# Row one-hots built per visit in an eight-slot ring on the Vector engine, packed visit table, and a permanent slot for the split node features

A Trainium2 kernel in raw Bass, reviewed for correctness before it was run.

## The reference

~~~python
import numpy as np
import jax
import jax.numpy as jnp
def _softmax(x, axis=-1):
    return jax.nn.softmax(x, axis=axis)
def _gelu(x):
    return jax.nn.gelu(x, approximate=True)
def _silu(x):
    return jax.nn.silu(x)
def _sigmoid(x):
    return jax.nn.sigmoid(x)
def _layernorm(x, axis=-1, eps=1e-05):
    m = jnp.mean(x, axis=axis, keepdims=True)
    v = jnp.var(x, axis=axis, keepdims=True)
    return (x - m) / jnp.sqrt(v + eps)
def _scatter_add(tgt, idx, src, axis=0):
    return tgt.at[idx].add(src)
def _segment_sum(src, seg, n):
    return jax.ops.segment_sum(src, seg, n)
kernel_name = 'mk_gnn_resnorm_d1_gnn_r8_daa57a'
def setup_inputs(seed: int=0):
    np.random.seed(seed)
    _w = jnp.asarray
    def _rec_inputs():
        import jax
        import jax.numpy as jnp
        _gk = jax.random.key(seed)
        x = -0.0001126 + 1 * jax.random.normal(jax.random.fold_in(_gk, 1), (1250, 768), jnp.float32)
        _s = jax.random.randint(jax.random.fold_in(_gk, 2), (10000,), 0, 1250, jnp.int32)
        _d = jax.random.randint(jax.random.fold_in(_gk, 3), (10000,), 0, 1250, jnp.int32)
        _loop = jnp.arange(1250, dtype=jnp.int32)
        src = jnp.concatenate([_s, _d, _loop])
        dst = jnp.concatenate([_d, _s, _loop])
        _o = jnp.argsort(dst, stable=True)
        src = src[_o]
        dst = dst[_o]
        edge_type_3 = jax.random.randint(jax.random.fold_in(_gk, 12), (21250,), 0, 3, jnp.int32)
        node_type_3 = jax.random.randint(jax.random.fold_in(_gk, 13), (1250,), 0, 3, jnp.int32)
        return (x, src, dst, edge_type_3, node_type_3)
    x, src, dst, edge_type_3, node_type_3 = _rec_inputs()
    def _L0_gnn_setup():
        import jax, jax.numpy as jnp
        import numpy as np
        NUM_NODES = 1250
        NUM_EDGES = 20000
        IN_CH = 768
        TYPE_DIM = 128
        HID = 768
        OUT = 768
        NUM_REL = 3
        NUM_NODE_TYPE = 3
        def _glorot(key, shape):
            fan_in, fan_out = (shape[-2], shape[-1])
            lim = (6.0 / (fan_in + fan_out)) ** 0.5
            return jax.random.uniform(key, shape, jnp.float32, -lim, lim)
        def rgcn_conv(h, src, dst, edge_type, w_rel, w_root, bias):
            num_nodes = h.shape[0]
            xw = jnp.einsum('nd,rde->rne', h, w_rel)
            msg = xw[edge_type, src]
            onehot = jax.nn.one_hot(edge_type, NUM_REL, dtype=h.dtype)
            count = jax.ops.segment_sum(onehot, dst, num_segments=num_nodes)
            inv = jnp.where(count > 0, 1.0 / jnp.maximum(count, 1.0), 0.0)
            msg = msg * inv[dst, edge_type][:, None]
            agg = jax.ops.segment_sum(msg, dst, num_segments=num_nodes)
            return agg + h @ w_root + bias
        key = jax.random.key(seed)
        ks = jax.random.split(key, 16)
        d1 = IN_CH + TYPE_DIM
        inp = {'x': jax.random.normal(ks[0], (NUM_NODES, IN_CH), jnp.float32), 'node_type': jax.random.randint(ks[1], (NUM_NODES,), 0, NUM_NODE_TYPE, jnp.int32), 'edge_index': jax.random.randint(ks[2], (2, NUM_EDGES), 0, NUM_NODES, jnp.int32), 'edge_type': jax.random.randint(ks[3], (NUM_EDGES,), 0, NUM_REL, jnp.int32), 'node_emb': jax.random.normal(ks[4], (NUM_NODE_TYPE, TYPE_DIM), jnp.float32), 'w_rel1': _glorot(ks[5], (NUM_REL, d1, d1)), 'w_root1': _glorot(ks[6], (d1, d1)), 'b1': jnp.zeros((d1,), jnp.float32), 'w_rel2': _glorot(ks[7], (NUM_REL, d1, HID)), 'w_root2': _glorot(ks[8], (d1, HID)), 'b2': jnp.zeros((HID,), jnp.float32), 'w_rel3': _glorot(ks[9], (NUM_REL, HID, OUT)), 'w_root3': _glorot(ks[10], (HID, OUT)), 'b3': jnp.zeros((OUT,), jnp.float32)}
        return inp
    _L0_gnn_all = _L0_gnn_setup()
    _L0_gnn_in = {k: v for k, v in _L0_gnn_all.items() if k in ('node_emb', 'w_rel1', 'w_root1', 'b1', 'w_rel2', 'w_root2', 'b2', 'w_rel3', 'w_root3', 'b3')}
    del _L0_gnn_all
    return {'x': x, 'src': src, 'dst': dst, 'edge_type_3': edge_type_3, 'node_type_3': node_type_3, 'L0_gnn_node_emb': _L0_gnn_in['node_emb'], 'L0_gnn_w_rel1': _L0_gnn_in['w_rel1'], 'L0_gnn_w_root1': _L0_gnn_in['w_root1'], 'L0_gnn_b1': _L0_gnn_in['b1'], 'L0_gnn_w_rel2': _L0_gnn_in['w_rel2'], 'L0_gnn_w_root2': _L0_gnn_in['w_root2'], 'L0_gnn_b2': _L0_gnn_in['b2'], 'L0_gnn_w_rel3': _L0_gnn_in['w_rel3'], 'L0_gnn_w_root3': _L0_gnn_in['w_root3'], 'L0_gnn_b3': _L0_gnn_in['b3']}
def reference(x, src, dst, edge_type_3, node_type_3, L0_gnn_node_emb, L0_gnn_w_rel1, L0_gnn_w_root1, L0_gnn_b1, L0_gnn_w_rel2, L0_gnn_w_root2, L0_gnn_b2, L0_gnn_w_rel3, L0_gnn_w_root3, L0_gnn_b3):
    import jax
    import jax.numpy as jnp
    def _L0_gnn_ref(x, node_type, edge_index, edge_type, node_emb, w_rel1, w_root1, b1, w_rel2, w_root2, b2, w_rel3, w_root3, b3):
        import jax, jax.numpy as jnp
        import numpy as np
        NUM_NODES = 1250
        NUM_EDGES = 20000
        IN_CH = 768
        TYPE_DIM = 128
        HID = 768
        OUT = 768
        NUM_REL = 3
        NUM_NODE_TYPE = 3
        def _glorot(key, shape):
            fan_in, fan_out = (shape[-2], shape[-1])
            lim = (6.0 / (fan_in + fan_out)) ** 0.5
            return jax.random.uniform(key, shape, jnp.float32, -lim, lim)
        def rgcn_conv(h, src, dst, edge_type, w_rel, w_root, bias):
            num_nodes = h.shape[0]
            xw = jnp.einsum('nd,rde->rne', h, w_rel)
            msg = xw[edge_type, src]
            onehot = jax.nn.one_hot(edge_type, NUM_REL, dtype=h.dtype)
            count = jax.ops.segment_sum(onehot, dst, num_segments=num_nodes)
            inv = jnp.where(count > 0, 1.0 / jnp.maximum(count, 1.0), 0.0)
            msg = msg * inv[dst, edge_type][:, None]
            agg = jax.ops.segment_sum(msg, dst, num_segments=num_nodes)
            return agg + h @ w_root + bias
        src, dst = (edge_index[0], edge_index[1])
        h = jnp.concatenate([x, node_emb[node_type]], axis=-1)
        h = jax.nn.relu(rgcn_conv(h, src, dst, edge_type, w_rel1, w_root1, b1))
        h = jax.nn.relu(rgcn_conv(h, src, dst, edge_type, w_rel2, w_root2, b2))
        h = jax.nn.relu(rgcn_conv(h, src, dst, edge_type, w_rel3, w_root3, b3))
        return h
    edge_index = jnp.stack([src, dst])
    x = _layernorm(x + _L0_gnn_ref(x, node_type_3, edge_index, edge_type_3, L0_gnn_node_emb, L0_gnn_w_rel1, L0_gnn_w_root1, L0_gnn_b1, L0_gnn_w_rel2, L0_gnn_w_root2, L0_gnn_b2, L0_gnn_w_rel3, L0_gnn_w_root3, L0_gnn_b3), axis=-1)
    return x
_drawn_inputs = setup_inputs
def setup_inputs(seed=0):
    import zlib
    import numpy as np
    out = dict(_drawn_inputs(seed))
    spreads = {'L0_gnn_b1': (0.0, 0.1), 'L0_gnn_b2': (0.0, 0.1), 'L0_gnn_b3': (0.0, 0.1)}
    factors = {}
    for name, (base, spread) in spreads.items():
        noise = np.random.default_rng([zlib.crc32(name.encode()), seed]).standard_normal(out[name].shape)
        drawn = base * np.exp(spread * noise) if base else spread * noise
        out[name] = jnp.asarray(drawn.astype(out[name].dtype))
    for name, factor in factors.items():
        out[name] = (out[name] * factor).astype(out[name].dtype)
    return out
~~~

## The kernel before

This version passed the check below.

Parts that the change does not touch are left out, as marked.

~~~python
from contextlib import ExitStack
import concourse.bass as bass
from concourse import mybir
P = 128
N = 1250
E = 21250
NREL = 3
DX = 768
DT = 128
NTYPE = 3
D1 = DX + DT
EPS = 1e-5
TK = 125
NT = N // TK
NB = 3
BW = 418
NP = NB * BW
CH = 128
NCH = -(-E // CH) + 1
WIN = 28
NW = -(-N // WIN)
NWP = NW * WIN
DW = NREL * WIN
TH = NT // 2
HW = TH * DW
ONEHOTS = 4
HEAD = 3
MINV = HEAD + 2
RG_BITS = 5
RG = 1 << RG_BITS
BANK = 512
K = [DX // P, D1 // P, DX // P]
KROOT = [K[0] + 1, K[1], K[2]]
OC = [D1 // P, DX // P, DX // P]
NL = 3
KMAX = 7
HALVES = 2
PIECES = (NREL + 1) * HALVES
WSLOTS = 4
KH = 4
F32 = mybir.dt.float32
F32R = mybir.dt.float32r
F16 = mybir.dt.float16
I32 = mybir.dt.int32
ALU = mybir.AluOpType
ACT = mybir.ActivationFunctionType
AX = mybir.AxisListType
def piece_chunks(layer, p):
    r, half = divmod(p, HALVES)
    k = KROOT[layer] if r == NREL else K[layer]
    mid = -(-k // 2)
    return (0, mid) if half == 0 else (mid, k)
def agg_base(layer, b):
    return sum(NB * NREL * K[x] for x in range(layer)) + b * NREL * K[layer]
def root_base(layer, b):
    return sum(NB * K[x] for x in range(layer)) + b * K[layer]
def out_base(layer, b):
    return sum(NB * OC[x] for x in range(layer)) + b * OC[layer]
def prep_base(layer):
    return sum(K[x] for x in range(layer))
def c_load_index(layer, b, r):
    return (layer * NB + b) * NREL + r
def c_slot(b, r):
    return (b * NREL + r) % 2
def c_loads_of_slot(layer, b, r):
    per_layer = [sum(c_slot(x, y) == s for x in range(NB) for y in range(NREL)) for s in range(2)]
    s = c_slot(b, r)
    return layer * per_layer[s] + sum(
        c_slot(x, y) == s for x in range(NB) for y in range(NREL) if (x, y) <= (b, r)
    )
def piece_dmas(layer, p):
    return 2 if layer == 0 and p == PIECES - 1 else 1
def w_loaded_value(layer, b, p):
    s = p % WSLOTS
    per = [16 * sum(piece_dmas(x, q) for q in range(s, PIECES, WSLOTS)) for x in range(NL)]
    before = sum(NB * OC[x] * per[x] for x in range(layer)) + b * OC[layer] * per[layer]
    within = 16 * sum(piece_dmas(layer, q) for q in range(s, p + 1, WSLOTS))
    return before + within, per[layer]
def build(nc, xT, x, src_cols, key_dst_cols, type_cols, dst_rows, node_cols, node_row, embT,
          w_emb, weights, biasT, out):
    with ExitStack() as ctx:
        def sb(name, shape, dt, stack=ctx):
            return stack.enter_context(nc.sbuf_tensor(name, shape, dt))
        def sem(name):
            return ctx.enter_context(nc.semaphore(name))
        def dram(name, shape, dt):
            return nc.dram_tensor(name, shape, dt).ap()
        counts_dram = dram("counts_dram", (NB, NREL, TK, NT, BW), F16)
        ew_dram = dram("ew_dram", (OC[0], P, P), F32)
        h_dram = [dram(f"h{layer + 1}T_dram", (OC[layer], P, NP), F32) for layer in range(NL)]
        hin = [xT, h_dram[0], h_dram[1]]
        cbuf = sb("count_slots", [P, 2, NT, BW], F16)
        invc = sb("inv_count", [P, NREL, NP], F32)
        ident = sb("ident", [P, P], F32)
        bias = sb("bias", [P, sum(OC)], F32)
        unscale = sb("unscale", [P, NL, KMAX], F32)
        scale = sb("scale", [P, 1], F32)
        hmax = sb("hmax", [P, 1], F32)
        hexp = sb("hexp", [P, 1], I32)
        eps = sb("eps", [P, 1], F32)
        stats = sb("ln_stats", [P, 12], F32)
        mean_var = sb("ln_mean_var", [P, 2], F32)
        std = sb("ln_std_dev", [P, 2], F32)
        type_node = sb("type_node", [P, NT, 32], F16)
        type_row = sb("type_row", [P, NP], F16)
        ones16 = sb("ones16", [P, P], F16)
        xbuf1 = sb("x_chunk", [P, NP], F32)
        xbufs = [cbuf[:, 1].rearrange("p t n -> p (t n)").bitcast(F32)[:, 0:NP], xbuf1[:, :]]
        bctx = ExitStack()
        row1h = sb("row_onehot", [P, NCH, TK], F16, bctx)
        csb = sb("counts", [P, NT, NREL, NWP], F16, bctx)
        col1h = sb("col_onehot", [P, ONEHOTS, NT * DW], F16, bctx)
        iota_row = sb("iota_row", [P, TK], F16, bctx)
        iota_col = sb("iota_col", [P, NT * DW], F16, bctx)
        win_no = sb("win_no", [P, NW + 1], F32, bctx)
        e_int = sb("e_int", [P, 3, NCH], I32, bctx)
        e_tile = sb("e_tile", [P, NCH], F32, bctx)
        e_row = sb("e_row", [P, NCH], F32, bctx)
        e_win = sb("e_win", [P, NCH], F32, bctx)
        e_col = sb("e_col", [P, NCH], F32, bctx)
        win_col = sb("win_col", [P, 2, NCH], F32, bctx)
        HC = NCH // 2
        dst_int = sb("dst_int", [HC, 2, CH], I32, bctx)
        dst_lim = sb("dst_lim", [HC, 4], F32, bctx)
        lim_diag = sb("lim_diag", [HC, 4, HC], F32, bctx)
        ones32 = sb("ones32", [P, P], F32, bctx)
        lims = sb("lims", [NW, 4 * HC], F32, bctx)
        w_start = sb("w_start", [NW, 2], F32, bctx)
        hit = sb("hit", [NW, 2, NCH], F32, bctx)
        ch_up = sb("ch_up", [NW, NCH], F32, bctx)
        ch_down = sb("ch_down", [NW, NCH], F32, bctx)
        ends = sb("ends", [NW, 4], F32, bctx)
        before = sb("before", [NW, NW], F32, bctx)
        visits = sb("visits", [1, 3 * NW], I32, bctx)
        node_int = sb("node_int", [P, NT], I32, bctx)
        node_f = sb("node_f", [P, NT], F32, bctx)
        iota_t = sb("iota_t", [P, 32], F32, bctx)
        row_int = sb("row_int", [P, N], I32, bctx)
        row_id = sb("row_id", [P, 1], F32, bctx)
        emb_sb = sb("emb_sb", [P, 32], F32, bctx)
        wemb_sb = sb("wemb_sb", [P, NREL + 1, D1], F32, bctx)
        ew_sb = sb("ew_sb", [P, D1], F32, bctx)
        bctx.close()
        hp = sb("h_parts", [P, 2, NT, KMAX * P], F16)
        gt = sb("g_parts", [P, (NREL + 1) * KMAX, 2, BW], F32R)
        wraw = sb("w_raw", [P, WSLOTS, KH * P], F32)
        wp = sb("w_parts", [P, WSLOTS, 2, KH * P], F32R)
        gtmp = sb("g_tmp", [P, 2, BW], F32)
        cmax = sb("count_max", [P, BW], F32)
        etmp = sb("emb_tmp", [P, BW], F32)
        rraw = sb("root_raw", [P, 2, BW], F32)
        ho = sb("h_out", [P, 2, BW], F32)
        ln = hp[:, :, :, :].rearrange("p a t d -> p (a t d)").bitcast(F32)
        ln_z = ln[:, 0:OC[2] * TK]
        LX, LY, LSLOT = 0, DX, 2 * DX
        def ln_part(t, at, width):
            return ln[0:TK, bass.ds((t & 1) * LSLOT + DX + at, width)]
        ps = ctx.enter_context(nc.psum_tensor("ps", [P, 8, BANK], F32))
        psf = ps[:, :, :].rearrange("p b n -> p (b n)")
        edges_in = sem("edges_in")
        rows_in = sem("rows_in")
        types_in = sem("types_in")
        emb_in = sem("emb_in")
        bias_in = sem("bias_in")
        const_made = sem("const_made")
        zeroed = sem("zeroed")
        edge_cols = sem("edge_cols")
        limits = sem("limits")
        lim_mm = sem("lim_mm")
        ranges = sem("ranges")
        range_mm = sem("range_mm")
        table = sem("table")
        row_diff = sem("row_diff")
        row_steps = sem("row_steps")
        win_cols = sem("win_cols")
        col_made = sem("col_made")
        onehot_used = sem("onehot_used")
        window_mm = sem("window_mm")
        window_out = sem("window_out")
        counts_stored = [sem(f"counts_stored{b}") for b in range(NB)]
        degree_mm = sem("degree_mm")
        inv_steps = sem("inv_steps")
        types_made = sem("types_made")
        type_row_made = sem("type_row_made")
        ew_mm = sem("ew_mm")
        ew_out = sem("ew_out")
# ... lines 187 to 209 left out
        w_used = sem("w_used")
        out_relu = sem("out_relu")
        h_stored = sem("h_stored")
        ln_loaded = sem("ln_loaded")
        ln_turned = sem("ln_turned")
        ln_steps = sem("ln_steps")
        ln_var = sem("ln_var")
        ln_std = sem("ln_std")
        ln_done = sem("ln_done")
        out_stored = sem("out_stored")
        FREE2 = 2
        LN_STEPS = 4
        E_ROW_STEPS = 3
        def visits_of(eng, w):
            return (eng.value_load(visits[0:1, bass.ds(w, 1)], min_val=0, max_val=NCH - MINV),
                    eng.value_load(visits[0:1, bass.ds(w + NW, 1)], min_val=MINV, max_val=NCH),
                    eng.value_load(visits[0:1, bass.ds(w + 2 * NW, 1)], min_val=0,
                                   max_val=NW * NCH))
        def chunk_of(first, i):
            return (first + i).with_bounds(min_val=0, max_val=NCH - 1)
        def wait_build_done(eng):
            for b in range(NB):
                eng.wait_ge(counts_stored[b], 16 * NREL)
            eng.wait_ge(ew_stored, 16)
            eng.wait_ge(types_made, 1 + NT)
            eng.wait_ge(type_row_made, 1)
        def wait_counts_used(eng, layer, b, r):
            eng.wait_ge(agg_mm, agg_base(layer, b) + (r + 1) * K[layer])
            if layer == 0:
                eng.wait_ge(emb_mm, b * NREL + r + 1)
        NLN0 = OC[2]
        block = ctx.enter_context(nc.Block())
        @block.sync
        def _(sp):
# ... lines 244 to 253 left out
            sp.dma_start(emb_sb[:, 0:NTYPE], embT).then_inc(emb_in, 16)
            sp.dma_start(bias[:, :], biasT).then_inc(bias_in, 16)
            def load_first_x(c):
                sp.wait_ge(turned, c - 1)
# ... lines 258 to 262 left out
            for b in range(NB):
                last = min(-(-(b + 1) * BW // WIN), NW)
                sp.wait_ge(window_out, FREE2 + last)
                for r in range(NREL):
# ... lines 267 to 322 left out
        def _(pool):
            pool.sem_inc(g_lo, FREE2)
            pool.sem_inc(root_lo, FREE2)
            pool.iota(iota_row[:, :], [[1, TK]], base=0, channel_multiplier=0,
                      allow_small_or_imprecise_dtypes=True).then_inc(const_made, 1)
            pool.iota(iota_col[:, :], [[1, NT * DW]], base=1, channel_multiplier=0,
                      allow_small_or_imprecise_dtypes=True).then_inc(const_made, 1)
            pool.iota(win_no[:, :], [[1, NW + 1]], base=0, channel_multiplier=0,
                      allow_small_or_imprecise_dtypes=True).then_inc(const_made, 1)
            pool.iota(w_start[:, 0:1], [[0, 1]], base=0, channel_multiplier=WIN,
                      allow_small_or_imprecise_dtypes=True).then_inc(const_made, 1)
            pool.iota(w_start[:, 1:2], [[0, 1]], base=WIN - 1, channel_multiplier=WIN,
                      allow_small_or_imprecise_dtypes=True).then_inc(const_made, 1)
            pool.iota(ch_up[:, :], [[1, NCH]], base=1, channel_multiplier=0,
                      allow_small_or_imprecise_dtypes=True).then_inc(const_made, 1)
            pool.iota(ch_down[:, :], [[-1, NCH]], base=NCH, channel_multiplier=0,
                      allow_small_or_imprecise_dtypes=True).then_inc(const_made, 1)
            pool.iota(iota_t[:, :], [[1, 32]], base=0, channel_multiplier=0,
                      allow_small_or_imprecise_dtypes=True).then_inc(const_made, 1)
            pool.iota(row_id[:, :], [[0, 1]], base=-96, channel_multiplier=1,
                      allow_small_or_imprecise_dtypes=True).then_inc(const_made, 1)
            pool.memset(ones32[:, :], 1.0).then_inc(const_made, 1)
            pool.memset(ones16[:, :], 1.0).then_inc(const_made, 1)
# ... lines 346 to 348 left out
            pool.affine_select(out=ident[:, :], in_=ones32[:, :], pattern=[[-1, P]], base=0,
                               compare_op=ALU.is_equal, fill=0.0, channel_multiplier=1)\
                .then_inc(const_made, 1)
            pool.affine_select(out=before[:, :], in_=ones32[0:NW, 0:NW], pattern=[[1, NW]], base=0,
                               compare_op=ALU.is_gt, fill=0.0, channel_multiplier=-1)\
                .then_inc(const_made, 1)
            def load_x(layer, c):
                n = prep_base(layer) - K[0] + c
                if n:
                    pool.wait_ge(x_loaded, n * 16)
                pool.dma_start(xbufs[0], hin[layer][c])\
                    .then_inc(x_loaded, 16)
            pool.wait_ge(edge_cols, E_ROW_STEPS)
            for g in range(0, NCH, RG):
                n = min(RG, NCH - g)
                pool.tensor_tensor(row1h[:, g:g + n, :],
                                   iota_row[:, :].unsqueeze(1).to_broadcast([P, n, TK]),
                                   e_row[:, g:g + n].unsqueeze(2).to_broadcast([P, n, TK]),
                                   ALU.subtract).then_inc(row_diff, 1)
            pool.wait_ge(types_in, 32)
            pool.tensor_copy(node_f[0:TK, :], node_int[0:TK, :]).then_inc(types_made, 1)
            pool.wait_ge(types_made, 1)
            for t in range(NT):
                pool.tensor_scalar(type_node[0:TK, t, :], iota_t[0:TK, :], node_f[0:TK, t:t + 1],
                                   None, ALU.is_equal).then_inc(types_made, 1)
            def low(layer, base, idx, tmp, at, hi_sem, hi_value, lo_sem):
                pool.wait_ge(hi_sem, hi_value)
                pool.tensor_tensor(gt[:, bass.ds(at, 1), 1, :].rearrange("p a n -> p (a n)"), tmp,
                                   gt[:, bass.ds(at, 1), 0, :].rearrange("p a n -> p (a n)")
                                   .bitcast(F32), ALU.subtract).then_inc(lo_sem, 1)
            for layer in range(NL):
                kk = K[layer]
# ... lines 381 to 420 left out
        def _(act):
            act.sem_inc(window_out, FREE2)
            act.sem_inc(out_relu, FREE2)
            act.sem_inc(out_stored, 16)
            act.sem_inc(h_stored, 16)
            def scale_x(n, xbuf=xbufs[0]):
                act.wait_ge(scale_steps, 4 * (n + 1))
                act.activation(xbuf[:, 0:N], xbuf[:, 0:N], ACT.Copy, scale=scale[:, 0:1])\
                   .then_inc(x_scaled, 1)
            def high_x(n, c):
                act.wait_ge(turned, n + 1)
                act.activation(hp[0:TK, 0, :, bass.ds(c * P, P)],
                               psf[0:TK, 4 * BANK:4 * BANK + NT * P]
                               .rearrange("p (t d) -> p t d", t=NT), ACT.Copy).then_inc(hp_hi, 1)
            def row_onehots(group):
                g = group * RG
                n = min(RG, NCH - g)
                rows = row1h[:, g:g + n, :]
                act.wait_ge(row_diff, group + 1)
                act.activation(rows, rows, ACT.Square).then_inc(row_steps, 1)
                act.wait_ge(row_steps, 2 * group + 1)
                act.activation(rows, rows, ACT.Relu, bias=1.0, scale=-1.0).then_inc(row_steps, 1)
            scale_x(0, xbufs[0])
            act.wait_ge(ew_mm, 1)
            act.activation(ew_sb[:, :].rearrange("p (a n) -> p a n", a=2),
                           ps[:, 2:4, 0:D1 // 2], ACT.Copy).then_inc(ew_out, 1)
            act.wait_ge(ew_out, 1)
            act.dma_start(ew_dram.rearrange("c p j -> p c j"),
                          ew_sb[:, :].rearrange("p (c j) -> p c j", c=OC[0])).then_inc(ew_stored, 16)
            for group in range(-(-NCH // RG)):
                row_onehots(group)
            with act.Fori(0, NW) as w:
                act.wait_ge(window_mm, w + 1)
                s = w & 1
                win = bass.ds(w * WIN, WIN)
                for half in range(2):
                    last = act.activation(csb[0:TK, half * TH:(half + 1) * TH, :, win],
                                          psf[0:TK, bass.ds(s * (2 * BANK) + half * BANK, HW)]
                                          .rearrange("p (t r j) -> p t r j", t=TH, r=NREL), ACT.Copy)
                last.then_inc(window_out, 1)
            high_x(0, 0)
            scale_x(1, xbufs[1])
            act.wait_ge(bias_in, 16)
# ... lines 464 to 467 left out
            def w_high(layer, b, p, c):
                first, per = w_loaded_value(layer, b, p)
                act.wait_ge(w_loaded[p % WSLOTS], c * per + first)
                q = (out_base(layer, b) + c) * PIECES + p
                act.wait_ge(w_used, q + 1)
# ... lines 473 to 475 left out
            def relu_out(layer, b, c):
# ... lines 477 to 479 left out
                o = ho[:, bass.ds(n & 1, 1), :].rearrange("p a n -> p (a n)")
                act.activation(o, psf[:, bass.ds((n & 1) * BANK + 2 * BANK, BW)], ACT.Relu,
                               bias=bias[:, bass.ds(c + sum(OC[:layer]), 1)]).then_inc(out_relu, 1)
                act.wait_ge(out_relu, n + 1 + FREE2)
                act.dma_start(h_dram[layer][bass.ds(c, 1), :, b * BW:(b + 1) * BW]
                              .rearrange("a p n -> (a p) n"), o).then_inc(h_stored, 16)
            def ln_std_of(t):
                act.wait_ge(ln_var, t + 2)
                act.activation(std[0:TK, 0:1], mean_var[0:TK, 1:2], ACT.Sqrt,
                               bias=eps[0:TK, 0:1]).then_inc(ln_std, 1)
            def store_ln(t):
                act.wait_ge(ln_done, FREE2 + t + 1)
# ... lines 492 to 494 left out
            for layer in range(NL):
                kk = K[layer]
                for b in range(NB):
# ... lines 498 to 534 left out
                    n1 = prep_base(layer + 1)
                    def out_step(c, first, last):
                        for p in range(WSLOTS, PIECES):
                            w_high(layer, b, p, c)
# ... lines 539 to 564 left out
        def _(dve):
# ... lines 566 to 570 left out
            def scale_of(layer, n, c, xbuf=xbufs[0]):
                if layer:
                    dve.wait_ge(x_loaded, (n - K[0] + 1) * 16)
                else:
                    dve.wait_ge(x_first_loaded[c % 2], (c // 2 + 1) * 16)
                if not (isinstance(n, int) and n == 0):
                    dve.wait_ge(x_scaled, n)
                dve.tensor_reduce(hmax[:, :], xbuf[:, 0:N], AX.X, ALU.max,
                                  apply_absolute_value=True).then_inc(scale_steps, 1)
                dve.wait_ge(scale_steps, 4 * n + 1)
                dve.tensor_scalar(hexp[:, :], hmax[:, :].bitcast(I32), 0xFF << 23, None,
                                  ALU.bitwise_and).then_inc(scale_steps, 1)
                dve.wait_ge(scale_steps, 4 * n + 2)
                u = unscale[:, layer, bass.ds(c, 1)].bitcast(I32)
                dve.tensor_scalar(u, hexp[:, :], float(14 << 23), float(13 << 23), ALU.max,
                                  ALU.subtract).then_inc(scale_steps, 1)
                dve.wait_ge(scale_steps, 4 * n + 3)
                dve.tensor_scalar(scale[:, :].bitcast(I32), u, -1.0, float(254 << 23), ALU.mult,
                                  ALU.add).then_inc(scale_steps, 1)
            def low_x(n, c):
                dve.wait_ge(hp_hi, n + 1)
                dve.tensor_tensor(hp[0:TK, 1, :, bass.ds(c * P, P)],
                                  psf[0:TK, 4 * BANK:4 * BANK + NT * P]
                                  .rearrange("p (t d) -> p t d", t=NT),
                                  hp[0:TK, 0, :, bass.ds(c * P, P)], ALU.subtract).then_inc(hp_lo, 1)
            scale_of(0, 0, 0, xbufs[0])
            dve.wait_ge(edges_in, 48)
            step = 0
            def quotient(out, a, by):
                nonlocal step
                dve.tensor_scalar(out, a, 1.0 / by, 0.5 / by - 0.5, ALU.mult, ALU.add)\
                   .then_inc(edge_cols, 1)
                dve.wait_ge(edge_cols, step + 1)
                dve.tensor_scalar(out, out, 1.5 * 2**23, 1.5 * 2**23, ALU.add, ALU.subtract)\
                   .then_inc(edge_cols, 1)
                dve.wait_ge(edge_cols, step + 2)
                step += 2
            def add_scaled(out, a, by, b):
                nonlocal step
                dve.scalar_tensor_tensor(out, a, float(by), b, ALU.mult, ALU.add)\
                   .then_inc(edge_cols, 1)
                dve.wait_ge(edge_cols, step + 1)
                step += 1
            quotient(e_tile[:, :], e_int[:, 0, :], TK)
            add_scaled(e_row[:, :], e_tile[:, :], -TK, e_int[:, 0, :])
            assert step == E_ROW_STEPS
            quotient(e_win[:, :], e_int[:, 1, :], WIN)
            add_scaled(e_col[:, :], e_win[:, :], -WIN, e_int[:, 1, :])
            add_scaled(e_col[:, :], e_int[:, 2, :], WIN, e_col[:, :])
            add_scaled(e_col[:, :], e_tile[:, :], DW, e_col[:, :])
            dve.tensor_scalar(e_col[:, :], e_col[:, :], 1.0, None, ALU.add).then_inc(edge_cols, 1)
            step += 1
            dve.wait_ge(rows_in, 16)
            dve.tensor_reduce(dst_lim[:, 0:2], dst_int[:, :, :], AX.X, ALU.min).then_inc(limits, 1)
            dve.tensor_reduce(dst_lim[:, 2:4], dst_int[:, :, :], AX.X, ALU.max).then_inc(limits, 1)
            dve.wait_ge(limits, 2)
            dve.wait_ge(const_made, 14)
            for j in range(4):
                dve.tensor_scalar(lim_diag[:, j, :], ident[0:HC, 0:HC], dst_lim[:, j:j + 1], None,
                                  ALU.mult).then_inc(limits, 1)
            dve.wait_ge(lim_mm, 1)
            dve.tensor_copy(lims[:, :], ps[0:NW, 0, 0:4 * HC]).then_inc(ranges, 1)
            dve.wait_ge(ranges, 1)
            dve.tensor_scalar(hit[:, 0, :], lims[:, 0:NCH], w_start[:, 1:2], None, ALU.is_le)\
               .then_inc(ranges, 1)
            dve.tensor_scalar(hit[:, 1, :], lims[:, NCH:2 * NCH], w_start[:, 0:1], None, ALU.is_ge)\
               .then_inc(ranges, 1)
            dve.wait_ge(ranges, 3)
# ... lines 639 to 643 left out
            dve.tensor_reduce(ends[:, 0:1], ch_up[:, :], AX.X, ALU.max).then_inc(ranges, 1)
            dve.tensor_reduce(ends[:, 1:2], ch_down[:, :], AX.X, ALU.max).then_inc(ranges, 1)
            dve.wait_ge(ranges, 8)
            dve.tensor_scalar(ends[:, 1:2], ends[:, 1:2], -1.0, float(NCH), ALU.mult, ALU.add)\
               .then_inc(ranges, 1)
            dve.wait_ge(ranges, 9)
            dve.tensor_tensor(ends[:, 3:4], ends[:, 0:1], ends[:, 1:2], ALU.subtract).then_inc(ranges, 1)
            dve.tensor_scalar(ends[:, 2:3], ends[:, 1:2], float(NCH - MINV), None, ALU.min)\
               .then_inc(ranges, 1)
            dve.wait_ge(ranges, 11)
            dve.tensor_scalar(ends[:, 3:4], ends[:, 3:4], float(MINV), None, ALU.max).then_inc(ranges, 1)
            dve.wait_ge(range_mm, 1)
            dve.tensor_copy(visits[:, :], ps[0:1, 1, 0:3 * NW]).then_inc(table, 1)
            dve.wait_ge(table, 1)
            def window_cols(w):
                dve.scalar_tensor_tensor(win_col[:, bass.ds(w & 1, 1), :].rearrange("p a n -> p (a n)"),
                                         e_win[:, :], win_no[:, bass.ds(w, 1)], e_col[:, :],
                                         ALU.is_equal, ALU.mult).then_inc(win_cols, 1)
            def col_onehot(w, v, chunk, first):
                dve.wait_ge(onehot_used, v + 1)
                if first:
                    dve.wait_ge(win_cols, w + 1)
                dve.tensor_scalar(col1h[:, bass.ds(v & (ONEHOTS - 1), 1), :]
                                  .rearrange("p a n -> p (a n)"), iota_col[:, :],
                                  win_col[:, bass.ds(w & 1, 1), bass.ds(chunk, 1)]
                                  .rearrange("p a n -> p (a n)"), None, ALU.is_equal)\
                   .then_inc(col_made, 1)
            window_cols(0)
            with dve.Fori(0, NW) as w:
                first, n, v0 = visits_of(dve, w)
                col_onehot(w, v0, first, True)
                dve.wait_ge(col_made, v0 + 1)
                window_cols(w + 1)
                for i in range(1, HEAD):
                    col_onehot(w, v0 + i, chunk_of(first, i), False)
                with dve.Fori(HEAD, n) as i:
                    col_onehot(w, v0 + i, chunk_of(first, i), False)
            scale_of(0, 1, 1, xbufs[1])
            low_x(0, 0)
            dve.memset(type_row[96:128, N:NP], 0.0)
            dve.wait_ge(types_in, 32)
            dve.tensor_scalar(type_row[96:128, 0:N], row_int[96:128, :], row_id[96:128, 0:1], None,
                              ALU.is_equal).then_inc(type_row_made, 1)
            wait_build_done(dve)
            def w_low(layer, b, p, c):
                q = (out_base(layer, b) + c) * PIECES + p
                dve.wait_ge(w_hi, q + 1)
                k0, k1 = piece_chunks(layer, p)
                n = (k1 - k0) * P
                dve.tensor_tensor(wp[:, p % WSLOTS, 1, 0:n], wraw[:, p % WSLOTS, 0:n],
                                  wp[:, p % WSLOTS, 0, 0:n].bitcast(F32), ALU.subtract)\
                   .then_inc(w_lo, 1)
            def ln_tile(t):
# ... lines 697 to 709 left out
                dve.wait_ge(ln_steps, t * LN_STEPS + 4)
                dve.tensor_scalar(y, y, mean_var[0:TK, 0:1], std[0:TK, 1:2], ALU.subtract,
                                  ALU.mult).then_inc(ln_done, 1)
            for layer in range(NL):
                kk = K[layer]
                for b in range(NB):
                    n0 = agg_base(layer, b)
                    cols = slice(b * BW, (b + 1) * BW)
                    def inverse_counts(r):
                        if layer:
                            return
                        n = (b * NREL + r) * 3
                        degree = ps[:, 2, 0:BW]
                        dve.wait_ge(degree_mm, b * NREL + r + 1)
                        dve.tensor_scalar(cmax[:, :], degree, 1.0, None, ALU.max)\
# ... lines 725 to 781 left out
                    n1 = prep_base(layer + 1)
                    def out_step(c, first, last):
                        for p in range(WSLOTS, PIECES):
                            w_low(layer, b, p, c)
# ... lines 786 to 794 left out
                    if split_next:
                        out_step(0, True, False)
                        with dve.Fori(1, OC[layer] - 1) as c:
                            out_step(c, False, False)
                        out_step(OC[layer] - 1, False, True)
                    elif norm:
                        for c in range(OC[layer]):
                            out_step(c, False, c == OC[layer] - 1)
                    else:
                        with dve.Fori(0, OC[layer] - 1) as c:
                            out_step(c, False, False)
                        out_step(OC[layer] - 1, False, True)
            for t in range(NLN0, NT):
                ln_tile(t)
        @block.tensor
        def _(pe):
            pe.sem_inc(onehot_used, ONEHOTS)
            pe.sem_inc(w_used, WSLOTS)
            def turn_x(n, xbuf=xbufs[0]):
                pe.wait_ge(x_scaled, n + 1)
                if not (isinstance(n, int) and n == 0):
                    pe.wait_ge(hp_lo, n)
                for t in range(NT):
# ... lines 818 to 822 left out
            for j in range(4):
                last = pe.matmul(ps[0:NW, 0, j * HC:(j + 1) * HC], ones32[0:HC, 0:NW],
                                 lim_diag[:, j, :], start=True, stop=True)
            last.then_inc(lim_mm, 1)
            pe.wait_ge(ranges, 12)
            pe.matmul(ps[0:1, 1, 0:NW], ends[:, 2:3], ident[0:NW, 0:NW], start=True, stop=True)
            pe.matmul(ps[0:1, 1, NW:2 * NW], ends[:, 3:4], ident[0:NW, 0:NW], start=True, stop=True)
            pe.matmul(ps[0:1, 1, 2 * NW:3 * NW], ends[:, 3:4], before[:, :], start=True, stop=True)\
              .then_inc(range_mm, 1)
            turn_x(0, xbufs[0])
            pe.wait_ge(emb_in, 32)
            for r in range(NREL + 1):
                for j in range(2):
                    last = pe.matmul(ps[32 * r:32 * r + 32, 2 + j, 0:D1 // 2], emb_sb[:, :],
                                     wemb_sb[:, r, j * (D1 // 2):(j + 1) * (D1 // 2)],
                                     start=True, stop=True)
            last.then_inc(ew_mm, 1)
            pe.wait_ge(ew_out, 1)
            pe.wait_ge(table, 1)
            def visit(w, v, chunk, first, end):
                after = chunk if end is None else end
                pe.wait_ge(row_steps, (after >> RG_BITS << 1) + 2)
                pe.wait_ge(col_made, v + 2)
                rows = row1h[:, bass.ds(chunk, 1), :].rearrange("p a n -> p (a n)")
                for half in range(2):
                    m = pe.matmul(psf[0:TK, bass.ds((w & 1) * (2 * BANK) + half * BANK, HW)], rows,
                                  col1h[:, bass.ds(v & (ONEHOTS - 1), 1), half * HW:(half + 1) * HW]
                                  .rearrange("p a n -> p (a n)"), start=first, stop=end is not None)
                return m
            with pe.Fori(0, NW) as w:
                first, n, v0 = visits_of(pe, w)
                pe.wait_ge(window_out, w + 1)
                visit(w, v0, first, True, None).then_inc(onehot_used, 1)
                for i in range(1, HEAD):
                    visit(w, v0 + i, chunk_of(first, i), False, None).then_inc(onehot_used, 1)
                with pe.Fori(HEAD, n - 1) as i:
                    visit(w, v0 + i, chunk_of(first, i), False, None).then_inc(onehot_used, 1)
                visit(w, v0 + n - 1, chunk_of(first, n - 1), False, first + n).then_inc(onehot_used, 1)
                pe.matmul(ps[0:1, 7, 0:1], ones16[:, 0:1], ones16[:, 0:1], start=True, stop=True)\
                  .then_inc(window_mm, 1)
            turn_x(1, xbufs[1])
            def degrees(b, r):
                if b or r:
                    pe.wait_ge(inv_steps, 3 * (b * NREL + r))
                pe.wait_ge(out_relu, FREE2 + out_base(0, b))
                for t in range(NT):
                    last = pe.matmul(ps[:, 2, 0:BW], ones16[0:TK, :], cbuf[0:TK, c_slot(b, r), t, :],
                                     start=(t == 0), stop=(t == NT - 1))
                last.then_inc(degree_mm, 1)
            def aggregate(layer, b, r, k):
# ... lines 873 to 875 left out
                for part in range(2):
                    for t in range(NT):
                        last = pe.matmul(psf[:, bass.ds((n & 1) * BANK, BW)],
                                         hp[0:TK, part, t, bass.ds(k * P, P)],
                                         cbuf[0:TK, c_slot(b, r), t, :],
                                         start=(part == 0 and t == 0), stop=(part == 1 and t == NT - 1))
                last.then_inc(agg_mm, 1)
                return last
            def transform(layer, b, c):
                n = out_base(layer, b) + c
                kk = K[layer]
                pe.wait_ge(out_relu, n + 1)
                for p in range(PIECES):
                    r, half = divmod(p, HALVES)
                    pe.wait_ge(w_lo, n * PIECES + (p + 1 + WSLOTS))
                    if half == 0:
                        if r < NREL:
                            pe.wait_ge(g_lo, FREE2 + agg_base(layer, b) + (r + 1) * kk)
                        else:
                            pe.wait_ge(root_lo, FREE2 + root_base(layer, b) + kk)
                            if layer == 0:
# ... lines 897 to 959 left out
def kernel(x, src, dst, edge_type_3, node_type_3, L0_gnn_node_emb, L0_gnn_w_rel1, L0_gnn_w_root1,
# ... lines 961 to 996 left out
    t = {name: nc.dram_tensor(name, a.shape, mybir.dt.from_np(a.dtype), kind="ExternalInput").ap()
         for name, a in arrays.items()}
    out = nc.dram_tensor("out", (N, DX), F32, kind="ExternalOutput").ap()
# ... lines 1000 to 1005 left out
~~~

## The change

The count build used to make every row one-hot in advance, on GpSimd and ScalarE, into a 42 KB tensor. This version makes each visit's row one-hot on VectorE beside its column one-hot, in a ring of eight slots that TensorE drains. Each window's first chunk, visit count and visit offset are packed into one int32, so each engine loads one word per window instead of three. The freed space lets `hp` live outside the build-phase allocations, so it no longer shares bytes with the row one-hots.

~~~diff
--- before.py
+++ after.py
@@ -22,13 +22,11 @@
 NWP = NW * WIN
 DW = NREL * WIN
 TH = NT // 2
 HW = TH * DW
-ONEHOTS = 4
+ONEHOTS = 8
 HEAD = 3
 MINV = HEAD + 2
-RG_BITS = 5
-RG = 1 << RG_BITS
 BANK = 512
 K = [DX // P, D1 // P, DX // P]
 KROOT = [K[0] + 1, K[1], K[2]]
 OC = [D1 // P, DX // P, DX // P]
@@ -88,8 +86,9 @@
         counts_dram = dram("counts_dram", (NB, NREL, TK, NT, BW), F16)
         ew_dram = dram("ew_dram", (OC[0], P, P), F32)
         h_dram = [dram(f"h{layer + 1}T_dram", (OC[layer], P, NP), F32) for layer in range(NL)]
         hin = [xT, h_dram[0], h_dram[1]]
+        hp = sb("h_parts", [P, 2, NT, KMAX * P], F16)
         cbuf = sb("count_slots", [P, 2, NT, BW], F16)
         invc = sb("inv_count", [P, NREL, NP], F32)
         ident = sb("ident", [P, P], F32)
         bias = sb("bias", [P, sum(OC)], F32)
@@ -106,9 +105,9 @@
         ones16 = sb("ones16", [P, P], F16)
         xbuf1 = sb("x_chunk", [P, NP], F32)
         xbufs = [cbuf[:, 1].rearrange("p t n -> p (t n)").bitcast(F32)[:, 0:NP], xbuf1[:, :]]
         bctx = ExitStack()
-        row1h = sb("row_onehot", [P, NCH, TK], F16, bctx)
+        row1h = sb("row_onehot", [P, ONEHOTS, TK], F16, bctx)
         csb = sb("counts", [P, NT, NREL, NWP], F16, bctx)
         col1h = sb("col_onehot", [P, ONEHOTS, NT * DW], F16, bctx)
         iota_row = sb("iota_row", [P, TK], F16, bctx)
         iota_col = sb("iota_col", [P, NT * DW], F16, bctx)
@@ -130,9 +129,10 @@
         ch_up = sb("ch_up", [NW, NCH], F32, bctx)
         ch_down = sb("ch_down", [NW, NCH], F32, bctx)
         ends = sb("ends", [NW, 4], F32, bctx)
         before = sb("before", [NW, NW], F32, bctx)
-        visits = sb("visits", [1, 3 * NW], I32, bctx)
+        visits = sb("visits", [1, NW], I32, bctx)
+        vfields = sb("visit_fields", [1, 3 * NW], I32, bctx)
         node_int = sb("node_int", [P, NT], I32, bctx)
         node_f = sb("node_f", [P, NT], F32, bctx)
         iota_t = sb("iota_t", [P, 32], F32, bctx)
         row_int = sb("row_int", [P, N], I32, bctx)
@@ -140,9 +140,8 @@
         emb_sb = sb("emb_sb", [P, 32], F32, bctx)
         wemb_sb = sb("wemb_sb", [P, NREL + 1, D1], F32, bctx)
         ew_sb = sb("ew_sb", [P, D1], F32, bctx)
         bctx.close()
-        hp = sb("h_parts", [P, 2, NT, KMAX * P], F16)
         gt = sb("g_parts", [P, (NREL + 1) * KMAX, 2, BW], F32R)
         wraw = sb("w_raw", [P, WSLOTS, KH * P], F32)
         wp = sb("w_parts", [P, WSLOTS, 2, KH * P], F32R)
         gtmp = sb("g_tmp", [P, 2, BW], F32)
@@ -169,10 +168,9 @@
         lim_mm = sem("lim_mm")
         ranges = sem("ranges")
         range_mm = sem("range_mm")
         table = sem("table")
-        row_diff = sem("row_diff")
-        row_steps = sem("row_steps")
+        row_made = sem("row_made")
         win_cols = sem("win_cols")
         col_made = sem("col_made")
         onehot_used = sem("onehot_used")
         window_mm = sem("window_mm")
@@ -218,14 +216,13 @@
         ln_done = sem("ln_done")
         out_stored = sem("out_stored")
         FREE2 = 2
         LN_STEPS = 4
-        E_ROW_STEPS = 3
         def visits_of(eng, w):
-            return (eng.value_load(visits[0:1, bass.ds(w, 1)], min_val=0, max_val=NCH - MINV),
-                    eng.value_load(visits[0:1, bass.ds(w + NW, 1)], min_val=MINV, max_val=NCH),
-                    eng.value_load(visits[0:1, bass.ds(w + 2 * NW, 1)], min_val=0,
-                                   max_val=NW * NCH))
+            word = eng.value_load(visits[0:1, bass.ds(w, 1)], min_val=0, max_val=2**31 - 1)
+            return ((word & 0xFF).with_bounds(min_val=0, max_val=NCH - MINV),
+                    ((word >> 8) & 0xFF).with_bounds(min_val=MINV, max_val=NCH),
+                    (word >> 16).with_bounds(min_val=0, max_val=NW * NCH))
         def chunk_of(first, i):
             return (first + i).with_bounds(min_val=0, max_val=NCH - 1)
         def wait_build_done(eng):
             for b in range(NB):
@@ -357,15 +354,8 @@
                 if n:
                     pool.wait_ge(x_loaded, n * 16)
                 pool.dma_start(xbufs[0], hin[layer][c])\
                     .then_inc(x_loaded, 16)
-            pool.wait_ge(edge_cols, E_ROW_STEPS)
-            for g in range(0, NCH, RG):
-                n = min(RG, NCH - g)
-                pool.tensor_tensor(row1h[:, g:g + n, :],
-                                   iota_row[:, :].unsqueeze(1).to_broadcast([P, n, TK]),
-                                   e_row[:, g:g + n].unsqueeze(2).to_broadcast([P, n, TK]),
-                                   ALU.subtract).then_inc(row_diff, 1)
             pool.wait_ge(types_in, 32)
             pool.tensor_copy(node_f[0:TK, :], node_int[0:TK, :]).then_inc(types_made, 1)
             pool.wait_ge(types_made, 1)
             for t in range(NT):
@@ -431,25 +421,15 @@
                 act.wait_ge(turned, n + 1)
                 act.activation(hp[0:TK, 0, :, bass.ds(c * P, P)],
                                psf[0:TK, 4 * BANK:4 * BANK + NT * P]
                                .rearrange("p (t d) -> p t d", t=NT), ACT.Copy).then_inc(hp_hi, 1)
-            def row_onehots(group):
-                g = group * RG
-                n = min(RG, NCH - g)
-                rows = row1h[:, g:g + n, :]
-                act.wait_ge(row_diff, group + 1)
-                act.activation(rows, rows, ACT.Square).then_inc(row_steps, 1)
-                act.wait_ge(row_steps, 2 * group + 1)
-                act.activation(rows, rows, ACT.Relu, bias=1.0, scale=-1.0).then_inc(row_steps, 1)
             scale_x(0, xbufs[0])
             act.wait_ge(ew_mm, 1)
             act.activation(ew_sb[:, :].rearrange("p (a n) -> p a n", a=2),
                            ps[:, 2:4, 0:D1 // 2], ACT.Copy).then_inc(ew_out, 1)
             act.wait_ge(ew_out, 1)
             act.dma_start(ew_dram.rearrange("c p j -> p c j"),
                           ew_sb[:, :].rearrange("p (c j) -> p c j", c=OC[0])).then_inc(ew_stored, 16)
-            for group in range(-(-NCH // RG)):
-                row_onehots(group)
             with act.Fori(0, NW) as w:
                 act.wait_ge(window_mm, w + 1)
                 s = w & 1
                 win = bass.ds(w * WIN, WIN)
@@ -612,9 +592,8 @@
                 dve.wait_ge(edge_cols, step + 1)
                 step += 1
             quotient(e_tile[:, :], e_int[:, 0, :], TK)
             add_scaled(e_row[:, :], e_tile[:, :], -TK, e_int[:, 0, :])
-            assert step == E_ROW_STEPS
             quotient(e_win[:, :], e_int[:, 1, :], WIN)
             add_scaled(e_col[:, :], e_win[:, :], -WIN, e_int[:, 1, :])
             add_scaled(e_col[:, :], e_int[:, 2, :], WIN, e_col[:, :])
             add_scaled(e_col[:, :], e_tile[:, :], DW, e_col[:, :])
@@ -652,16 +631,31 @@
                .then_inc(ranges, 1)
             dve.wait_ge(ranges, 11)
             dve.tensor_scalar(ends[:, 3:4], ends[:, 3:4], float(MINV), None, ALU.max).then_inc(ranges, 1)
             dve.wait_ge(range_mm, 1)
-            dve.tensor_copy(visits[:, :], ps[0:1, 1, 0:3 * NW]).then_inc(table, 1)
+            dve.tensor_copy(vfields[:, :], ps[0:1, 1, 0:3 * NW]).then_inc(table, 1)
             dve.wait_ge(table, 1)
+            for i, shift in ((1, 8), (2, 16)):
+                field = vfields[:, i * NW:(i + 1) * NW]
+                dve.tensor_scalar(field, field, shift, None, ALU.logical_shift_left)\
+                   .then_inc(table, 1)
+            dve.wait_ge(table, 3)
+            dve.tensor_tensor(visits[:, :], vfields[:, 0:NW], vfields[:, NW:2 * NW], ALU.bitwise_or)\
+               .then_inc(table, 1)
+            dve.wait_ge(table, 4)
+            dve.tensor_tensor(visits[:, :], visits[:, :], vfields[:, 2 * NW:3 * NW], ALU.bitwise_or)\
+               .then_inc(table, 1)
+            dve.wait_ge(table, 5)
             def window_cols(w):
                 dve.scalar_tensor_tensor(win_col[:, bass.ds(w & 1, 1), :].rearrange("p a n -> p (a n)"),
                                          e_win[:, :], win_no[:, bass.ds(w, 1)], e_col[:, :],
                                          ALU.is_equal, ALU.mult).then_inc(win_cols, 1)
-            def col_onehot(w, v, chunk, first):
+            def onehots(w, v, chunk, first):
                 dve.wait_ge(onehot_used, v + 1)
+                dve.tensor_scalar(row1h[:, bass.ds(v & (ONEHOTS - 1), 1), :]
+                                  .rearrange("p a n -> p (a n)"), iota_row[:, :],
+                                  e_row[:, bass.ds(chunk, 1)], None, ALU.is_equal)\
+                   .then_inc(row_made, 1)
                 if first:
                     dve.wait_ge(win_cols, w + 1)
                 dve.tensor_scalar(col1h[:, bass.ds(v & (ONEHOTS - 1), 1), :]
                                   .rearrange("p a n -> p (a n)"), iota_col[:, :],
@@ -670,15 +664,15 @@
                    .then_inc(col_made, 1)
             window_cols(0)
             with dve.Fori(0, NW) as w:
                 first, n, v0 = visits_of(dve, w)
-                col_onehot(w, v0, first, True)
+                onehots(w, v0, first, True)
                 dve.wait_ge(col_made, v0 + 1)
                 window_cols(w + 1)
                 for i in range(1, HEAD):
-                    col_onehot(w, v0 + i, chunk_of(first, i), False)
+                    onehots(w, v0 + i, chunk_of(first, i), False)
                 with dve.Fori(HEAD, n) as i:
-                    col_onehot(w, v0 + i, chunk_of(first, i), False)
+                    onehots(w, v0 + i, chunk_of(first, i), False)
             scale_of(0, 1, 1, xbufs[1])
             low_x(0, 0)
             dve.memset(type_row[96:128, N:NP], 0.0)
             dve.wait_ge(types_in, 32)
@@ -837,28 +831,28 @@
                                      wemb_sb[:, r, j * (D1 // 2):(j + 1) * (D1 // 2)],
                                      start=True, stop=True)
             last.then_inc(ew_mm, 1)
             pe.wait_ge(ew_out, 1)
-            pe.wait_ge(table, 1)
-            def visit(w, v, chunk, first, end):
-                after = chunk if end is None else end
-                pe.wait_ge(row_steps, (after >> RG_BITS << 1) + 2)
+            pe.wait_ge(table, 5)
+            def visit(w, v, first, last):
+                pe.wait_ge(row_made, v + 1)
                 pe.wait_ge(col_made, v + 2)
-                rows = row1h[:, bass.ds(chunk, 1), :].rearrange("p a n -> p (a n)")
+                slot = bass.ds(v & (ONEHOTS - 1), 1)
+                rows = row1h[:, slot, :].rearrange("p a n -> p (a n)")
                 for half in range(2):
                     m = pe.matmul(psf[0:TK, bass.ds((w & 1) * (2 * BANK) + half * BANK, HW)], rows,
-                                  col1h[:, bass.ds(v & (ONEHOTS - 1), 1), half * HW:(half + 1) * HW]
-                                  .rearrange("p a n -> p (a n)"), start=first, stop=end is not None)
+                                  col1h[:, slot, half * HW:(half + 1) * HW]
+                                  .rearrange("p a n -> p (a n)"), start=first, stop=last)
                 return m
             with pe.Fori(0, NW) as w:
-                first, n, v0 = visits_of(pe, w)
+                _, n, v0 = visits_of(pe, w)
                 pe.wait_ge(window_out, w + 1)
-                visit(w, v0, first, True, None).then_inc(onehot_used, 1)
+                visit(w, v0, True, False).then_inc(onehot_used, 1)
                 for i in range(1, HEAD):
-                    visit(w, v0 + i, chunk_of(first, i), False, None).then_inc(onehot_used, 1)
+                    visit(w, v0 + i, False, False).then_inc(onehot_used, 1)
                 with pe.Fori(HEAD, n - 1) as i:
-                    visit(w, v0 + i, chunk_of(first, i), False, None).then_inc(onehot_used, 1)
-                visit(w, v0 + n - 1, chunk_of(first, n - 1), False, first + n).then_inc(onehot_used, 1)
+                    visit(w, v0 + i, False, False).then_inc(onehot_used, 1)
+                visit(w, v0 + n - 1, False, True).then_inc(onehot_used, 1)
                 pe.matmul(ps[0:1, 7, 0:1], ones16[:, 0:1], ones16[:, 0:1], start=True, stop=True)\
                   .then_inc(window_mm, 1)
             turn_x(1, xbufs[1])
             def degrees(b, r):
~~~

## The check

The check is the build for the chip, then a run in the instruction-level simulator with its race detector on. The run must end, and the outputs must be finite and agree with the reference within bounds. The ways it can end:

A. it passes
B. a data race: two accesses to the same memory (SBUF, PSUM or DRAM) that nothing orders, a PSUM bank conflict among them
C. a semaphore race: a wait that different increments can meet, or an increment or clear that is not ordered with a wait and can change what the wait sees
D. deadlock or hang: instructions wait on each other for ever, whether the build finds the cycle, the simulator stops, or the run times out
E. NaN or inf turns up in an output or on the way
F. wrong values: finite, but they differ from the reference by more than the check allows
G. a read of memory that was never written or still holds another tile's data, or an access out of bounds
H. the build refuses the kernel: no space, an operand or instruction that the hardware rules do not allow, or a check of the builder such as low-precision accumulation
I. the chip stops the program with an error

## The review, before the run

**Ring slots.** This is the riskiest part.
- VectorE writes `row1h` and `col1h` slot `v & 7` after `dve.wait_ge(onehot_used, v + 1)`.
- The semaphore starts at `ONEHOTS` = 8, so the wait means visits 0..v-8 are finished. Visit v-8 was the slot's last user.
- The increment sits on the second half's matmul, after both halves have read the slot.
- `row1h` is now reused rather than held whole, and it has the same guard as `col1h`.

**Producer to TensorE.**
- `row_made` is new, starts at 0 and gains one per visit. `pe.wait_ge(row_made, v + 1)` therefore means rows 0..v exist.
- `col_made` is still waited at `v + 2`. That implies an initial count of one in elided lines, and it agrees with VectorE's own `wait_ge(col_made, v0 + 1)` before `window_cols(w + 1)`. The change leaves that convention alone.
- Both engines make n visits per window: VectorE 1 + 2 + (n-3), TensorE 1 + 2 + (n-4) + 1.

**Inputs of the row one-hot.**
- `e_row` is waited inside `add_scaled`.
- `iota_row` comes from GpSimd and is covered by `dve.wait_ge(const_made, 14)`.
- Values 0..124 are exact in fp16, so `is_equal` matches the old Square/Relu result.
- - Padded edges are cancelled by the column one-hot: `win_col` is never positive for them and `iota_col` starts at 1.

**Packed table.**
- `table` counts copy 1, shifts 2 and 3, ORs 4 and 5. The waits are 1, 3, 4, 5, so each same-engine read-after-write has the semaphore that the Trainium skill's "VectorE: DVE Perf Modes" page requires.
- TensorE waits for 5.
- Widths: first ≤ 163 and n ≤ 168 fit 8 bits. v0 ≤ 7560, shifted by 16, stays below 2^31.
- Shift and OR are exact on int32 raw bits, per the Trainium skill's page on DVE scalar operands and raw-bit mode. An integer immediate already serves `bitwise_and` in `scale_of`.
- `>>`, `&` and `with_bounds` on loaded values were all used before. The bounds on n keep both inner loops at one trip or more.

**Space (bytes per partition).**
- Permanent tensors with `hp`: about 40,940 + 35,840 = 76,780.
- - The build phase drops 40,000 for `row1h`, gains 6,720 for `col1h` and 180 for `visits` and `vfields` together, giving about 130,314. The total is near 207,094.
- The later phase needs about 208,364 in both versions and already fitted.

**New aliasing after `bctx.close()`.**
- `ho` (from about 205,020) now overlaps `ew_sb` (to about 207,094), which it did not before. A ScalarE write of `ho` follows TensorE output that waits on `w_lo`. VectorE produces `w_lo` only after `wait_build_done(dve)`, which includes `ew_stored`.
- `rraw` and `etmp` now overlap `wemb_sb`. Its TensorE reads precede `ew_mm`, `ew_out` and `ew_stored`. `rraw` overlapped `ew_sb` before, so its loader already needed that ordering.
- `e_row` and `iota_row` lie under `wraw` and `gt`. Their last reads reach TensorE by `row_made`, then `window_mm`, `window_out` and `counts_stored`.
- `hp` shares with nothing. Apart from the view `ln_z`, its visible uses stay in partitions `0:TK`, so losing leftover row one-hot bytes exposes no unwritten read there.

**Removed waits.**
- `row_steps` also ordered TensorE after GpSimd's constants. `ones16` is still ordered through `ranges` 12, behind VectorE's wait for `const_made` 14.
- GpSimd no longer waits on `edge_cols`. Its next visible work waits on `types_in`.

**PSUM.** VectorE's copy of bank 1 precedes `table` 1, so window 0 cannot overwrite it early. Window double buffering through `window_out` is unchanged.

**Deadlock.** VectorE can run eight visits ahead, TensorE needs one, and ScalarE's window loop needs only `window_mm`. No cycle appears.

**Least trust.** The builder must accept `value_load` with `max_val=2**31 - 1` and bounded fields derived from it. Next come the shifted overlaps, whose loader waits are partly in elided lines.

A 87%, B 4%, C 1%, D 1%, E 1%, F 2%, G 1%, H 3%, I 0%.

Forecast: A.

## The result

The version passed the check.

## An earlier try

An earlier version of this change failed with a data race:

~~~text
RaceCondition: Single-core race (core 0)
WRITE(h_parts) without proper synchronization with prior op READ(counts) that updates counts_stored0 to 16, but this WRITE only waited on counts_stored0 >= 0. The prior op is SDMA packets on HWDGE queue of SP (qSPDynamicHW) engines 0,1,2,3,4 (#12 on engine 0).
Prior Instruction I-67 :  SP DMACopy wait:S[window_out]>=17 out=[dt.float16@counts_dram_set:[[418, 1250], [1, 1], [1, 418]]] in=[dt.float16@counts_set:[[37800, 125], [3780, 10], [1, 418]]] queue=qSPDynamicHW mode=Copy oob_is_err=True cce_op=AluOpType.bypass single_packet=False ant_dge_precooked=False  update:S[counts_stored0]+=16
Current Instruction I-2602 : ACT Activation wait:S[turned]>=1 out=[dt.float16@h_parts_set:[[17920, 125], [896, 10], [1, 128]]] in=[dt.float32@ps_set+2048:[[4096, 125], [1, 1280]], 0, 1, 0] func=ActivationFunctionType.Copy  update:S[hp_hi]++1
~~~

From that version to this one:

~~~diff
--- before.py
+++ after.py
@@ -81,18 +81,19 @@
             return stack.enter_context(nc.sbuf_tensor(name, shape, dt))
         def sem(name):
             return ctx.enter_context(nc.semaphore(name))
         def dram(name, shape, dt):
             return nc.dram_tensor(name, shape, dt).ap()
         counts_dram = dram("counts_dram", (NB, NREL, TK, NT, BW), F16)
         ew_dram = dram("ew_dram", (OC[0], P, P), F32)
         h_dram = [dram(f"h{layer + 1}T_dram", (OC[layer], P, NP), F32) for layer in range(NL)]
         hin = [xT, h_dram[0], h_dram[1]]
+        hp = sb("h_parts", [P, 2, NT, KMAX * P], F16)
         cbuf = sb("count_slots", [P, 2, NT, BW], F16)
         invc = sb("inv_count", [P, NREL, NP], F32)
         ident = sb("ident", [P, P], F32)
         bias = sb("bias", [P, sum(OC)], F32)
         unscale = sb("unscale", [P, NL, KMAX], F32)
         scale = sb("scale", [P, 1], F32)
         hmax = sb("hmax", [P, 1], F32)
         hexp = sb("hexp", [P, 1], I32)
         eps = sb("eps", [P, 1], F32)
@@ -134,19 +135,18 @@
         node_int = sb("node_int", [P, NT], I32, bctx)
         node_f = sb("node_f", [P, NT], F32, bctx)
         iota_t = sb("iota_t", [P, 32], F32, bctx)
         row_int = sb("row_int", [P, N], I32, bctx)
         row_id = sb("row_id", [P, 1], F32, bctx)
         emb_sb = sb("emb_sb", [P, 32], F32, bctx)
         wemb_sb = sb("wemb_sb", [P, NREL + 1, D1], F32, bctx)
         ew_sb = sb("ew_sb", [P, D1], F32, bctx)
         bctx.close()
-        hp = sb("h_parts", [P, 2, NT, KMAX * P], F16)
         gt = sb("g_parts", [P, (NREL + 1) * KMAX, 2, BW], F32R)
         wraw = sb("w_raw", [P, WSLOTS, KH * P], F32)
         wp = sb("w_parts", [P, WSLOTS, 2, KH * P], F32R)
         gtmp = sb("g_tmp", [P, 2, BW], F32)
         cmax = sb("count_max", [P, BW], F32)
         etmp = sb("emb_tmp", [P, BW], F32)
         rraw = sb("root_raw", [P, 2, BW], F32)
         ho = sb("h_out", [P, 2, BW], F32)
         ln = hp[:, :, :, :].rearrange("p a t d -> p (a t d)").bitcast(F32)
~~~

## Why

The riskiest place is not the ring but where `hp` lives. The earlier try decides this: it differs from the passing version only in the position of the `hp = sb("h_parts", ...)` line.

In the kernel before, `hp` was allocated after `bctx.close()`, so it started at the same address as `row1h`. That tensor took 168 × 125 × 2 = 42,000 bytes per partition, and `hp` takes 35,840, so `hp` lay wholly over `row1h`. This was safe. ScalarE writes `hp` in `high_x(0, 0)` after its window loop, whose last `act.wait_ge(window_mm, w + 1)` means that TensorE has read its last row one-hot.

With eight slots, `row1h` is 2,000 bytes, and `csb` (75,600 bytes) starts right after it. An `hp` allocated after `bctx.close()` would then lie over `csb`. The reader of `csb` is the SP DMA into `counts_dram`, and ScalarE waits for no `counts_stored` before `high_x(0, 0)`. The tool named exactly this: `WRITE(h_parts) without proper synchronization with prior op READ(counts)`. Its `wait:S[window_out]>=17` is `FREE2` plus 15 windows, the store of the first column block. With `hp` allocated ahead of `bctx`, no other allocation shares its bytes (`ln` is a view of `hp` itself), and the race is gone.

Moving `hp` out also shifts every later tensor back by 35,840 bytes against the start of the build region. The passing run with the race detector reported none of these new overlaps as unordered. The ordering that can be read:
- `gt` lay over `csb` before and still does.
- `ho` now lies over `ew_sb`. Its write takes TensorE output (the wait for it is in lines left out), TensorE waits on `w_lo` first, and VectorE issues `w_low` only after `wait_build_done(dve)`, which waits for `ew_stored`.

The ring holds by its counts. `pe.sem_inc(onehot_used, ONEHOTS)` starts the semaphore at 8. `dve.wait_ge(onehot_used, v + 1)` then needs visits 0 to v − 8 finished, and v − 8 is the slot's last user. The increment sits on the second of the two matmuls that read the slot. A start value left at 4 would only have shortened the run-ahead; one above 8 would have let VectorE overwrite a slot still being read.

TensorE waits for both producers: `pe.wait_ge(row_made, v + 1)` and `pe.wait_ge(col_made, v + 2)`. A start of one for `col_made` is inferred from that wait and from VectorE's `wait_ge(col_made, v0 + 1)`. Both engines make n visits per window: 1 + 2 + (n − 3) and 1 + 2 + (n − 4) + 1.

The packed word holds because first is at most 163 and n at most 168, so each fits eight bits. The visit offset is at most 7,560, so its shifted value stays below 2^31. Each dependent step waits for the one before it (`table` at 1, 3, 4, 5), and TensorE waits for 5. Had TensorE kept the old `pe.wait_ge(table, 1)`, it could have loaded `visits` before the ORs; not run.

The row one-hot compares `iota_row` with `e_row`. Both hold small integers that fp16 represents exactly, so it equals the old Square and Relu result.

The evidence does not settle whether any of these waits is redundant, nor whether the version is faster.

## On a chip

The pass covers order and values in the simulator; no timing or chip run is shown. The packing relies on shift and OR being exact on raw 32-bit lanes, which the Trainium skill's page on DVE scalar operands and raw-bit mode states. The waits between dependent VectorE steps rest on the code, and the skill's VectorE page says why a chip needs them.

## The review in hindsight

The forecast was right. The step that decided it was recomputing the address map after the shrink of `row1h`: "`hp` shares with nothing", then going through which build tensors the shifted `gt`, `ho`, `rraw` and `etmp` now cover. That is the place where the earlier try had failed. The ring and table counts were worked out with real numbers and agree with the code.

The review did not say what the moved `hp` line protects. It treated the move as harmless, but did not note that leaving `hp` after `bctx.close()` would have put it over `csb` with nothing ordering its first write after the SP DMA's read. One detail is inexact: "`rraw` and `etmp` now overlap `wemb_sb`". By the unpadded sums, the old `etmp` (159,064 to 160,736 bytes past the base) already covered the tail of `wemb_sb` (ending at 159,830), so only the `rraw` overlap with it is new.

## What to carry to other kernels

When a tensor in a region that is later reused is shrunk, recompute which old tensor each later one now covers. An overlap that was safe against one reader can move onto another reader, here a DMA, that no wait covers. For every new pair, name the last accesses to the old tensor, reads and writes, and the wait that the first writer makes on each. When a whole tensor becomes a ring, check the start count, the wait value and that the release sits on the last reader of the slot.
